# A change to a kernel

A Trainium2 kernel in raw Bass. Each change is traced through the code before it is run; then its result is given, and at the end why.

## The inputs

From the reference program:

~~~python
kernel_name = 'mk_xattn_ffn_d2_seqx_r4_91e8bc'
~~~

The reference program's inputs, by name, type and shape:

~~~text
x: float32 [4, 512, 512]
ctx_1024: float32 [4, 512, 256]
L0_xattn_in_proj_w: float32 [512, 256]
L0_xattn_conv_w: float32 [512, 1, 4]
L0_xattn_conv_b: float32 [512]
L0_xattn_x_proj_w: float32 [48, 512]
L0_xattn_dt_proj_w: float32 [512, 16]
L0_xattn_dt_proj_b: float32 [512]
L0_xattn_A_log: float32 [512, 16]
L0_xattn_D: float32 [512]
L0_ffn_Wr: float32 [512, 32]
L0_ffn_Wg: float32 [32, 512, 352]
L0_ffn_Wu: float32 [32, 512, 352]
L0_ffn_Wd: float32 [32, 352, 512]
L0_ffn_Wsg: float32 [512, 1408]
L0_ffn_Wsu: float32 [512, 1408]
L0_ffn_Wsd: float32 [1408, 512]
L0_ffn_Wse: float32 [512, 1]
L1_xattn_Wq: float32 [512, 512]
L1_xattn_bq: float32 [512]
L1_xattn_Wk: float32 [256, 512]
L1_xattn_bk: float32 [512]
L1_xattn_Wv: float32 [256, 512]
L1_xattn_bv: float32 [512]
L1_xattn_Wkv_dca: float32 [256, 1024]
L1_xattn_bkv_dca: float32 [1024]
L1_xattn_qn_w: float32 [32]
L1_xattn_qn_b: float32 [32]
L1_xattn_kn_w: float32 [32]
L1_xattn_kn_b: float32 [32]
L1_xattn_kn_dca_w: float32 [32]
L1_xattn_kn_dca_b: float32 [32]
L1_xattn_Wo: float32 [512, 512]
L1_xattn_bo: float32 [512]
L1_ffn_router_w: float32 [512, 32]
L1_ffn_router_bias: float32 [32]
L1_ffn_w_gate: float32 [32, 512, 256]
L1_ffn_w_up: float32 [32, 512, 256]
L1_ffn_w_down: float32 [32, 256, 512]
L1_ffn_sw_gate: float32 [512, 512]
L1_ffn_sw_up: float32 [512, 512]
L1_ffn_sw_down: float32 [512, 512]
~~~

## The kernel

This version passes the check below. Parts that the changes do not touch are left out, as marked.

~~~python
from contextlib import ExitStack
import numpy as np
import concourse.bass as bass
from concourse import mybir
F32 = mybir.dt.float32
BF16 = mybir.dt.bfloat16
I32 = mybir.dt.int32
ALU = mybir.AluOpType
ACT = mybir.ActivationFunctionType
AX_X = mybir.AxisListType.X
P = 128
B, S, H = 4, 512, 512
T = B * S
NT = T // P
TB = S // P
KH = H // P
# ... lines 17 to 19 left out
NST, RK, CONV = 16, 16, 4
XD = RK + 2 * NST
E = 32
F0, FS0, CAP, K0 = 352, 1408, 64, 4
F1, FS1, K1 = 256, 512, 8
# ... lines 25 to 32 stand in the diff
XW = H + 32
ROWS0 = 4
NH, HD = 16, 32
# ... lines 36 to 40 left out
ND = HG * DCA
SCALE = float(HD) ** -0.5
# ... lines 43 to 48 left out
def hold(eng, sem, value, held):
    eng.wait_ge(sem, value)
    eng.sem_inc(held, 1)
class Pools:
    def __init__(self, nc, ctx):
        self.nc, self.ctx, self.sems, self.from0 = nc, ctx, [], []
    def sb(self, name, shape, dt=F32):
        return self.ctx.enter_context(self.nc.sbuf_tensor(name, shape, dt))
# ... lines 57 to 64 left out
    def start_at_one(self):
        for i, s in enumerate(s for s in self.sems if s not in self.from0):
            (self.nc.gpsimd, self.nc.vector, self.nc.scalar, self.nc.sync)[i % 4].sem_inc(s, 1)
# ... lines 68 to 71 left out
def constants(nc, pl, c):
    c["ident"] = pl.sb("ident", [P, P])
    c["zeros"] = pl.sb("zeros", [P, P])
    c["ones_bf"] = pl.sb("ones_bf", [P, P], BF16)
# ... lines 76 to 82 stand in the diff
    with ExitStack() as ctx, nc.Block() as block:
# ... lines 84 to 90 stand in the diff
            pool.memset(tri_all[:, :], 1.0).then_inc(filled, 1)
            pool.memset(c["zeros"][:, :], 0.0).then_inc(filled, 1)
# ... lines 93 to 99 stand in the diff
            pool.affine_select(out=tri_all[:, :], in_=tri_all[:, :], compare_op=ALU.is_gt, fill=0.0,
                               base=0, pattern=[[1, P]], channel_multiplier=-1).then_inc(made, 1)
        @block.vector
        def _(dve):
            dve.wait_ge(made, 2)
            dve.wait_ge(filled, 7)
# ... lines 106 to 109 left out
            dve.tensor_copy(c["tile_no"][:, :], tile_i[:, :]).then_inc(cast, 1)
def mamba_stage(nc, pl0, c, I, D, x):
    with ExitStack() as ctx:
        pl = Pools(nc, ctx)
        ctx.callback(pl.clear)
        RING = 4
        HB = TB // 2
# ... lines 117 to 151 left out
        sem = {n: pl.sem0("m_" + n) for n in (
            "win", "weights", "xin", "ctxin", "pad", "aexp", "aneg", "diag", "inproj", "xpadc", "conv", "u", "xproj",
            "xdc", "bcout", "bcin0", "bcin1", "bcin2", "bcin3", "dtmm", "abs", "relu", "exp", "onep", "corr", "ln",
            "soft", "dtsum", "dt", "du", "dA", "dBu", "scan", "hc", "dterm", "sum", "stats", "ve", "rs", "nb", "gate", "yz",
            "tr", "xadd", "zfill", "tap", "tapped")}
# ... lines 157 to 159 left out
        half = lambda h: slice(h * HB, (h + 1) * HB)
# ... lines 161 to 163 left out
        with nc.Block() as block:
# ... lines 165 to 300 left out
                act.wait_ge(sem["pad"], 2)
# ... lines 302 to 350 left out
                dve.memset(xpad[:, :, 0:CONV - 1], 0.0).then_inc(sem["pad"], 1)
                dve.memset(dA[:, :, :, 0:1], 0.0).then_inc(sem["diag"], 1)
                dve.memset(one[:, :], 1.0).then_inc(sem["pad"], 1)
# ... lines 354 to 461 left out
            def _(pe):
# ... lines 463 to 499 left out
                def through(b):
                    if b > 0:
                        pe.wait_ge(sem["yz"], TB * b)
                    for t in range(TB):
                        i = pe.matmul(ps_y[:, t, :], d_diag[:, t, :], u[:, t, :], start=True, stop=False,
                                      skip_group_check=True)
                    i.then_inc(sem["dterm"], 1)
                def turned(b, ls):
                    for lt in ls:
# ... lines 509 to 515 left out
                        if b < B - 1:
                            pe.matmul(ps_w[:, lt % 2, :], c["ident"][:, :], x[:, b * TB + lt, :], start=True, stop=False,
                                      skip_group_check=True)
# ... lines 519 to 548 left out
                pe.wait_ge(sem["pad"], 2)
# ... lines 550 to 590 left out
    step(dve.tensor_tensor(gt, vals, kth, ALU.is_gt), wait=False)
    step(dve.tensor_tensor(eq, vals, kth, ALU.is_equal))
    step(dve.tensor_reduce(cnt, gt, AX_X, ALU.add), wait=False)
    step(dve.tensor_tensor_scan(cum.rearrange(flat), seg.rearrange(flat), eq.rearrange(flat), 0.0, ALU.mult, ALU.add))
    step(dve.tensor_tensor(cum, cum, bc(cnt, 2, W), ALU.add))
    step(dve.scalar_tensor_tensor(out=eq.rearrange(flat), in0=cum.rearrange(flat), scalar=float(k),
                                  in1=eq.rearrange(flat), op0=ALU.is_le, op1=ALU.mult))
    step(dve.tensor_tensor(gt, gt, eq, ALU.add))
def route_stage(nc, c, I, D, x, L, route, ahead=None, out=None):
    K, FS = (K0, FS0) if L == 0 else (K1, FS1)
    FC = FS // P
    NR = E + 1 if L == 0 else E
    R = f"r{L}_"
# ... lines 604 to 607 left out
    with ExitStack() as ctx:
        pl = Pools(nc, ctx)
        ctx.callback(pl.clear)
        sb = lambda n, shape, dt=F32: pl.sb(R + n, shape, dt)
# ... lines 612 to 614 left out
        wd = sb("wd", [P, FC, H])
# ... lines 616 to 632 left out
        else:
# ... lines 634 to 637 left out
            base = sb("base", [P, E])
# ... lines 639 to 649 left out
        token_i = sb("token_i", [P, NT], I32)
# ... lines 651 to 653 left out
        if L == 1:
            bias = route["bias"]
# ... lines 656 to 661 left out
            gcum = sb("gcum", [P, NT, GR])
            ones_e = sb("ones_e", [P, E])
            past = sb("past", [P, E])
# ... lines 665 to 672 stand in the diff
        ps_g = pl.ps(R + "ps_g", [P, 2, S])
        ps_u = pl.ps(R + "ps_u", [P, 2, S])
        ps_l = (ps_r, ps_p)
        lgT = [v[:, :, :].rearrange("p t e -> p (t e)") for v in (pos, sel)] if L == 0 else [sg[:, i, :] for i in range(2)]
        sem = {n: pl.sem(R + n) for n in (
            "win", "winfirst", "wdin", "wrin", "stats", "ve", "rs", "xn", "tr", "xnT", "logits", "lgT", "back", "lg", "centred", "score", "gate",
            "chain", "sel", "pos", "idx", "idx0", "g", "u", "sg", "h", "down", "xadd", "eid", "eidout", "iota", "ones", "seg", "xout", "ahead")}
# ... lines 680 to 687 left out
        with nc.Block() as block:
            @block.sync
            def _(sp):
# ... lines 691 to 695 left out
                sp.dma_start(wd[:, :, :], I[f"wsd{L}"].rearrange(tiled, p=P)).then_inc(sem["wdin"], 16)
                if L == 0:
# ... lines 698 to 701 left out
                    for b in range(B):
# ... lines 703 to 724 left out
                        if b == 2:
                            sp.wait_ge(sem["u"], 1 + B * FC)
                            load(A["row0"], D["xs0"][0:P, :])
                            tile_weights(I, W[1], 1, load)
                            for t in range(1, ROWS0):
                                load(route["xs"][:, t, :], D["xs0"][t * P:(t + 1) * P, :])
# ... lines 731 to 733 left out
                    sp.wait_ge(sem["ahead"], 1 + 16 * loads[0])
                else:
                    for a in range(2):
# ... lines 737 to 743 stand in the diff
                        sp.wait_ge(sem["xadd"], 1 + TB * (b + 1))
                        sp.dma_start(out[b * S:(b + 1) * S, :].rearrange("(t p) h -> p t h", p=P),
                                     x[:, b * TB:(b + 1) * TB, :]).then_inc(sem["xout"], 16)
                    sp.wait_ge(sem["eidout"], 1 + 16)
                    sp.wait_ge(sem["ahead"], 1 + 48 * AHEAD)
                    sp.wait_ge(sem["xout"], 1 + 16 * (B + 2))
            @block.gpsimd
            def _(pool):
# ... lines 752 to 760 left out
                pool.iota(token_i[:, :], [[P, NT]], base=1, channel_multiplier=1).then_inc(sem["iota"], 1)
# ... lines 762 to 781 left out
            def _(act):
                def turned(b):
                    for t in range(b * TB, (b + 1) * TB):
                        act.wait_ge(sem["tr"], 1 + t + 1)
                        act.activation(xnT[:, b, :, (t % TB) * P:(t % TB + 1) * P],
                                       ps_t[:, t % 2, :].rearrange("p (k s) -> p k s", s=P), ACT.Copy).then_inc(sem["xnT"], 1)
                def row_logits(b):
# ... lines 789 to 792 left out
                    act.activation(lgT[b % 2][0:top, :], ps_l[b % 2][0:top, :], ACT.Copy).then_inc(sem["lgT"], 1)
                def scores(b):
                    act.wait_ge(sem["back"], 1 + b + 1)
                    back = ps_l[b % 2][:, 0:TB * NR].rearrange("p (t e) -> p t e", e=NR)
                    if L == 0:
                        act.activation(lgs[:, b * TB:(b + 1) * TB, :], back, ACT.Copy).then_inc(sem["lg"], 1)
# ... lines 799 to 827 left out
            def _(dve):
                done = [0]
                def step(ins, wait=True):
                    ins.then_inc(sem["chain"], 1)
                    done[0] += 1
                    if wait:
                        dve.wait_ge(sem["chain"], 1 + done[0])
                    return ins
                def pause():
                    dve.sem_inc(c["held"], 1)
# ... lines 838 to 865 left out
                        dve.wait_ge(sem["down"], 1 + TB * b)
                    dve.tensor_tensor(h[:, f, :], ps_u[:, f % 2, :], sg[:, f % 2, :], ALU.mult)\
                       .then_inc(sem["h"], 1)
                def slots_of(b, base1, between=None):
# ... lines 870 to 888 left out
                    for j in range(TB):
                        step(dve.tensor_tensor(hit[:, j, :, :], hit[:, j, :, :], bc(weight[:, j, :], 1, K), ALU.mult),
                             wait=j == TB - 1)
# ... lines 892 to 916 left out
                        dve.wait_ge(sem["down"], 1 + TB * b + j + 1)
# ... lines 918 to 934 left out
                dve.wait_ge(sem["iota"], 1 + 1)
                step(dve.tensor_copy(xn[:, :, XU - 1], token_i[:, :]), wait=False)
# ... lines 937 to 943 left out
                else:
                    four = sb_[:, :, :].rearrange("p t (g i) -> p (t g) i", i=GR // 2)
                    for half in (range(0, NT // 2), range(NT // 2, NT)):
                        dve.wait_ge(sem["lg"], 1 + (half[-1] + 1) // TB)
# ... lines 948 to 951 left out
                        step(dve.tensor_tensor(mx01, four[:, gat, 0], four[:, gat, 1], ALU.max), wait=False)
                        step(dve.tensor_tensor(mn01, four[:, gat, 0], four[:, gat, 1], ALU.min), wait=False)
                        step(dve.tensor_tensor(mx23, four[:, gat, 2], four[:, gat, 3], ALU.max), wait=False)
# ... lines 955 to 957 left out
                        step(dve.tensor_tensor(mn23, mx01, mx23, ALU.min), wait=False)
# ... lines 959 to 969 left out
                step(dve.tensor_copy(selb[:, :, :], sel[:, :, :]), wait=False)
                step(dve.tensor_copy(by_expert(chosen), sel[:, :, :]))
                step(dve.tensor_tensor_scan(so_far, seg_t[:, :, :].rearrange("p e t -> p (e t)"), chosen, 0.0, ALU.mult, ALU.add))
                step(dve.tensor_copy(allb[:, :], by_expert(so_far)[:, NT - 1, :]), wait=False)
# ... lines 974 to 983 left out
                step(dve.tensor_copy(pos[:, :, :].rearrange("p t e -> p (t e)"), ps_p[:, :]))
                if L == 0:
# ... lines 986 to 1006 stand in the diff
                    slots_of(0, base1, lambda: product(0, FIRST + 2))
                    dve.wait_ge(sem["gate"], 1 + 1)
# ... lines 1009 to 1042 left out
            def _(pe):
                if L == 0:
                    pe.wait_ge(sem["wrin"], 1 + 16)
                def turn(b):
# ... lines 1047 to 1053 left out
                def logits(b):
# ... lines 1055 to 1057 left out
                    for k in range(KH):
                        if L == 0:
                            i = pe.matmul(ps_l[b % 2][0:NR, :], wr[:, k, :], xnT[:, b, k, :], start=k == 0, stop=k == KH - 1)
                        else:
                            i = pe.matmul(ps_l[b % 2][k * E:(k + 1) * E, :], wr[:, k, :], xnT[:, b, k, :], start=True, stop=True,
                                          skip_group_check=True, tile_position=(0, k * E))
# ... lines 1064 to 1091 left out
                def down(b):
# ... lines 1093 to 1098 left out
                        i.then_inc(sem["down"], 1)
# ... lines 1100 to 1151 left out
            "wd": tile[:, 2 * g:2 * g + 6 * H].rearrange("p (e c n) -> p e c n", e=2, c=3)}
# ... lines 1153 to 1159 left out
def expert_stage0(nc, c, I, D, x, A, first, xs):
    FR = F0 - 2 * P
    TILES = E // 2
    RING = 3
    XR = ROWS0
    HR = 3
# ... lines 1166 to 1172 left out
    with ExitStack() as ctx:
        pl = Pools(nc, ctx)
        ctx.callback(pl.clear)
        W = first + [tile_views(pl.sb("e0_w2", [P, NT * XW]))]
        row = lambda t: A["row0"] if t == 0 else xs[:, t % XR, :]
        row_there = lambda eng, t: eng.wait_ge(row_in[t % XR], 16 * (t // XR))
        xsT = pl.sb("e0_xsT", [P, 2, KH, P])
        sg = pl.sb("e0_sg", [P, F0])
        h = pl.sb("e0_h", [P, 2, F0])
        hT = pl.sb("e0_hT", [P, 2, 3, P])
        yo = pl.sb("e0_yo", [P, RING, H])
        slot_i = pl.sb("e0_sloti", [P, TILES], I32)
        slot1 = pl.sb("e0_slot1", [P, TILES])
        spare_i = pl.sb("e0_sparei", [P, 1], I32)
        spare1 = pl.sb("e0_spare1", [P, 1])
# ... lines 1188 to 1190 left out
        pad = pl.sb("e0_pad", [P, 2, 1])
        row_f = pl.sb("e0_rowf", [P, 2, 1])
        dest = pl.sb("e0_dest", [P, RING, 1], I32)
# ... lines 1194 to 1203 left out
        ps_g = pl.ps("e0_psg", [P, 512])
        ps_u = pl.ps("e0_psu", [P, 512])
        ps_h = pl.ps("e0_psh", [P, 512])
        ps_o = pl.ps("e0_pso", [P, 2, 512])
        ps_a = pl.ps("e0_psa", [P, 2, 512])
        sem = {n: pl.sem0("e0_" + n) for n in (
            "in0", "in1", "in2", "row0", "row1", "row2", "row3", "hin", "maskin", "tr", "xsT", "g", "u", "sg", "h", "htr", "hT",
            "down", "yo", "out", "preset", "iota", "named", "chosen", "rowed", "dest", "const", "ctxd", "meaned", "centred",
            "full0", "full1", "free0", "free1", "cent", "sq", "var", "rstd", "hn", "scaled", "mixed", "kdm")}
# ... lines 1213 to 1225 left out
        with nc.Block() as block:
# ... lines 1227 to 1233 left out
                        sp.wait_ge(sem["down"], t - RING + 1)
                        sp.wait_ge(sem["dest"], t - RING + 1)
# ... lines 1236 to 1247 left out
                pool.iota(slot_i[:, :], [[P, TILES]], base=1, channel_multiplier=1).then_inc(sem["iota"], 1)
                pool.iota(spare_i[:, :], [[1, 1]], base=T + 1, channel_multiplier=1).then_inc(sem["iota"], 1)
# ... lines 1250 to 1256 left out
                                   pattern=[[0, 1]], channel_multiplier=1).then_inc(sem["iota"], 1)
# ... lines 1258 to 1265 left out
                    pool.wait_ge(sem["yo"], t + 1)
# ... lines 1267 to 1299 left out
                    act.wait_ge(sem["down"], t + 1)
# ... lines 1301 to 1303 left out
                    act.wait_ge(sem["dest"], t + 1)
                    act.activation(yo[:, t % RING, :], ps_o[:, t % 2, :], ACT.Copy, scale=wrow[:, t % RING, :]).then_inc(sem["yo"], 1)
# ... lines 1306 to 1342 left out
                    dve.tensor_copy(xsT[:, t % 2, :, :], ps_x[:, :].rearrange("p (k s) -> p k s", s=P)).then_inc(sem["xsT"], 1)
# ... lines 1344 to 1346 left out
                    dve.tensor_copy(hT[0:FR, t % 2, 2, :], ps_h[0:FR, 2 * P:3 * P]).then_inc(sem["hT"], 1)
# ... lines 1348 to 1357 left out
                        dve.wait_ge(sem["yo"], t - RING + 1)
# ... lines 1359 to 1368 left out
                    dve.tensor_tensor(dest[:, q, :], row_f[:, t % 2, :], which[:, :], ALU.add).then_inc(sem["dest"], 1)
# ... lines 1370 to 1427 left out
                dve.wait_ge(sem["iota"], 3)
# ... lines 1429 to 1465 left out
            def _(pe):
                half = lambda z: slice(z * CAP, (z + 1) * CAP)
# ... lines 1468 to 1472 left out
                        pe.wait_ge(sem["xsT"], t)
# ... lines 1474 to 1476 left out
                def up(t):
                    pe.wait_ge(sem["xsT"], t + 1)
# ... lines 1479 to 1481 left out
                    for ps, w, name in ((ps_g, "wg", "g"), (ps_u, "wu", "u")):
                        if t > 0:
                            pe.wait_ge(sem["sg"] if name == "g" else sem["h"], t)
                        for k in range(KH):
                            for z in range(2):
                                i = pe.matmul(ps[half(z), 0:F0], xsT[:, t % 2, k, half(z)], W[t % RING][w][:, z, k, :],
                                              start=k == 0, stop=k == KH - 1, tile_position=(0, z * CAP),
                                              skip_group_check=True)
# ... lines 1490 to 1493 left out
                        pe.wait_ge(sem["hT"], t)
# ... lines 1495 to 1497 left out
                def down(t):
                    pe.wait_ge(sem["hT"], t + 1)
                    if t >= 2:
                        pe.wait_ge(sem["yo"], t - 1)
# ... lines 1502 to 1505 left out
                    i.then_inc(sem["down"], 1)
# ... lines 1507 to 1557 left out
def expert_weights(sp, I, W, e, s, sem):
    for a, name in ((0, "wg1"), (1, "wu1")):
        sp.dma_start(W["wgu"][:, s, :, a * F1:(a + 1) * F1], I[name][bass.ds(e, 1), :, :]
                     .rearrange("o (p k) f -> p (o k) f", k=KH)).then_inc(sem, 16)
    sp.dma_start(W["wd"][:, s, :, :], I["wd1"][bass.ds(e, 1), :, :]
                 .rearrange("o (p c) n -> p (o c) n", c=F1 // P)).then_inc(sem, 16)
def expert_stage1(nc, c, I, D, x, ends, W, out):
    with ExitStack() as ctx:
        pl = Pools(nc, ctx)
        ctx.callback(pl.clear)
        NW = F1 // P
        RING = RING1
        OUT = 2 * RING
        assert E % RING == 0
        assert AHEAD == RING - 1
        wgu, wd = W["wgu"], W["wd"]
        assert OUT == 2 * RING
        GROUPS = -(-NTILE1 // RING)
        DQ = 32
        NQ = P // DQ
        RECW = 2 * K1 + 1
        xs = pl.sb("e1_xs", [P, 2, RING * NQ, P])
        rec = pl.sb("e1_rec", [P, 2, RING, XW - H])
        xsT = pl.sb("e1_xsT", [P, 2, KH, P])
        sg = pl.sb("e1_sg", [P, 2, F1])
# ... lines 1583 to 1622 stand in the diff
                def refill(e, q):
                    last = sp.value_load(ends[0:1, bass.ds(e, 1)], min_val=0, max_val=NTILE1)
                    hold(sp, sem["down"], 1 + last, c["held"])
                    s = (q + RING - 1) % RING
                    expert_weights(sp, I, W, e + RING - 1, s, landed[s])
                with sp.Fori(0, E // RING - 1) as i:
                    for q in range(RING):
                        announce(q, i)
                        refill(i * RING + q, q)
                for q in range(RING):
                    announce(q, E // RING - 1)
                    if q == 0:
                        refill(E - RING, 0)
# ... lines 1636 to 1660 stand in the diff
                    for q in range(OUT):
# ... lines 1662 to 1669 stand in the diff
                    act.wait_ge(sem["gu"], 1 + t + 1)
                    act.wait_ge(sem["h"], 1 + t)
                    act.activation(sg[:, q % 2, :], ps_g[:, q % 2, 0:F1], ACT.Silu).then_inc(sem["sg"], 1)
                def empty(t, q, first=False):
                    act.wait_ge(sem["down"], 1 + t + 1)
                    if not first:
                        act.wait_ge(sem["added"], 1 + t - OUT + 1)
                    act.wait_ge(sem["dest"], 1 + t + 1)
                    act.activation(yo[:, q % OUT, :], ps_o[:, q % 2, :], ACT.Copy, scale=wrow[:, q % OUT, :])\
                       .then_inc(sem["yo"], 1)
                def load_rows(row0, r):
                    for a in range(NQ):
                        act.dma_start(xs[a * DQ:(a + 1) * DQ, r, :, :],
                                      D["xs1"][bass.ds(row0, RING * P), a * P:(a + 1) * P].rearrange("(s j) c -> j s c", j=DQ))\
                           .then_inc(rows_in[r], 16)
# ... lines 1685 to 1690 stand in the diff
                        load_rows((t + RING + 2) * P, q // RING)
                    if q % RING == 1:
                        hold(act, sem["dest"], 1 + t - 1, c["held"])
                        load_rec((t + RING - 1) * P, 1 - q // RING)
# ... lines 1695 to 1723 stand in the diff
                def turned_rows(t, q, n, first=False):
                    if q % RING == 0:
                        dve.wait_ge(rows_in[q // RING % 2], 16 * NQ * n)
                    if not first:
                        dve.wait_ge(sem["gu"], 1 + t - 1)
                    part = slice(q % RING * NQ, (q % RING + 1) * NQ)
                    dve.transpose(xsT[:, q % 2, :, :].rearrange("p k (s j) -> p k s j", j=DQ),
                                  xs[:, q // RING % 2, part, :].rearrange("p s (i k) -> p k s i", k=KH)).then_inc(sem["xsT"], 1)
                def turned_hidden(t, q):
                    dve.wait_ge(sem["htr"], 1 + t + 1)
                    dve.tensor_copy(hT[:, q % 2, :, :], ps_h[:, q % 2, 0:NW * P].rearrange("p (c s) -> p c s", s=P))\
                       .then_inc(sem["hT"], 1)
# ... lines 1736 to 1756 stand in the diff
                        t = i * OUT + q
                        if not (last and q == REST - 1):
                            turned_rows(t + 1, q + 1, i + (q + 1) // OUT + 1)
                        if not (first and q == 0):
# ... lines 1761 to 1776 stand in the diff
                a_round(TURNS - 1, last=True)
                turned_hidden(NTILE1 - 1, REST - 1)
# ... lines 1779 to 1792 stand in the diff
                    for a in range(NW):
# ... lines 1794 to 1806 stand in the diff
                        t = i * RING + q
                        e = expert_of(t)
# ... lines 1809 to 1811 left out
                        if not (first and q == 0):
                            down(t - 1, q + RING - 1, first and q == 1)
                pe.wait_ge(sem["ids"], 1 + 16)
# ... lines 1815 to 1817 left out
                a_round(ROUNDS - 1, last=True)
                turn_hidden(NTILE1 - 1, LAST - 1)
                down(NTILE1 - 1, LAST - 1)
def attention_stage(nc, c, I, D, x, A, ln1, wr1, bias1):
# ... lines 1822 to 1864 left out
    with ExitStack() as ctx:
        pl = Pools(nc, ctx)
        ctx.callback(pl.clear)
        sb = lambda n, shape, dt=F32: pl.sb("a_" + n, shape, dt)
        HR = 3
# ... lines 1870 to 1901 left out
        sem = {n: pl.sem0("a_" + n) for n in (
            "win", "wvin", "ctx0", "ctx1", "summed", "meaned", "vefirst", "rsfirst",
            "stats", "ve", "rs", "xn", "full0", "full1", "free0", "free1", "cent", "sq", "var", "root", "rstd", "hn",
            "sdmax", "sdsub", "sdexp", "sdsum", "sdinv",
            "pd", "zfill", "s1", "max", "s2", "exp", "add", "acc", "recip", "scaledo", "bias", "last", "lastve", "lastrs", "router")}
# ... lines 1907 to 1922 left out
        with nc.Block() as block:
# ... lines 1924 to 1988 left out
                            .then_inc(sem["add"], 1)
# ... lines 1990 to 1992 left out
                        pool.wait_ge(sem["add"], TB * G + a + 1)
# ... lines 1994 to 2306 left out
                    dve.bn_stats(st1[:, j, :], x[:, b * TB + j, :]).then_inc(sem["last"], 1)
                def spread(b):
                    dve.wait_ge(sem["last"], 2 * TB * b + TB)
                    for j in range(TB):
                        dve.bn_aggr(ln1[:, b * TB + j, 0:2], st1[:, j, :]).then_inc(sem["last"], 1)
                    dve.wait_ge(sem["last"], 2 * TB * (b + 1))
# ... lines 2313 to 2460 left out
            def _(pe):
# ... lines 2462 to 2574 left out
                def total(b, g):
# ... lines 2576 to 2580 left out
                    for part in range(2):
                        for hh in range(HG):
# ... lines 2583 to 2586 left out
                            m = pe.matmul(ps[hh * HD:(hh + 1) * HD, at, :], w, src, start=part == 0, stop=part == 1,
                                          skip_group_check=True, tile_position=(0, hh * HD))
                    done(m, name)
                def weigh(b, g):
# ... lines 2591 to 2596 left out
                    for a in range(TB):
                        top = keys_in(a)
                        for hh in range(HG):
                            col = (g * HG + hh) * HD
                            m = pe.matmul(ps[hh * HD:(hh + 1) * HD, at, :], v[0:top, a, col:col + HD],
                                          pt[0:top, (TB * G + a) % SLOTS, hh, :], start=a == 0, stop=a == TB - 1,
                                          skip_group_check=True, tile_position=(0, hh * HD))
                    done(m, name)
                def weigh_d(b, g):
                    name = ("DC", b, g)
                    at = room(name)
                    half = slice(ND * (b % 2), ND * (b % 2) + ND)
# ... lines 2609 to 2725 left out
def program(nc, I, out, upto=9):
    with ExitStack() as ctx:
        pl = Pools(nc, ctx)
        D = {"bc": nc.dram_tensor("bc_rows", (B * 2 * NST, S), F32).ap(),
# ... lines 2730 to 2736 stand in the diff
        mamba_stage(nc, pl, c, I, D, x)
        scat0 = pl.sb("scat0", [P, NT, K0], I32)
        ln1 = pl.sb("ln1", [P, NT, 3])
        wr1 = pl.sb("wr1", [P, KH, E])
        bias1 = pl.sb("bias1", [P, E])
        with ExitStack() as held:
            shared = Pools(nc, held)
            xnT0 = shared.sb("r0_xnT", [P, B, KH, S])
            A = attention_tiles(shared, xnT0, x)
            with ExitStack() as early:
                held0 = Pools(nc, early)
                tile0 = held0.sb("e0_w0", [P, NT * XW])
                wide = held0.sb("r0_wgu", [P, 2 * KH * FS0])
                first = [tile_views(tile0), tile_views(wide[:, 0:NT * XW])]
                xs0 = wide[:, NT * XW:NT * XW + ROWS0 * XW].rearrange("p (t w) -> p t w", t=ROWS0)
                route0 = {"scat": scat0, "xnT": xnT0, "A": A, "W": first, "xs": xs0,
                          "wg": wide[:, 0:KH * FS0].rearrange("p (k n) -> p k n", k=KH),
# ... lines 2754 to 2761 left out
        if upto >= 5:
            route1 = {"ln": ln1, "wr": wr1, "bias": bias1, "scat": pl.sb("scat1", [P, NT, K1], I32), "ends": pl.sb("ends", [1, 1 + E], I32)}
            W = {"wgu": pl.sb("e1_wgu", [P, RING1, KH, 2 * F1]), "wd": pl.sb("e1_wd", [P, RING1, F1 // P, H])}
# ... lines 2765 to 2769 left out
        with nc.Block() as block:
            @block.sync
            def _(sp):
                sp.dma_start(out[0:T, :].rearrange("(t p) h -> p t h", p=P), x[:, :, :]).then_inc(stored, 16)
# ... lines 2774 to 2810 left out
~~~

## The check

Each version is built for the chip and then run in the instruction-level simulator with its race detector on. The run must end, and the outputs must be finite and agree with the reference within bounds. A version can fail by a data race, a semaphore race, a deadlock, NaN or inf, wrong values, a read of memory that it has not written, or a refusal by the build. The simulator fills memory that was never written with NaN and refuses most reads of bytes that still belong to an earlier tile.

## Change 1, to the kernel above

~~~diff
--- before.py
+++ after.py
@@ -25,8 +25,10 @@
 GR, GSEL = 8, 4
 ROUTED = 2.5
 NSLOT0 = E * CAP
-NTILE1 = (T * K1 + E * (P - 1)) // P
-NSLOT1 = (NTILE1 + 1) * P
+HALF = P // 2
+NHALF1 = (T * K1 + E * (HALF - 1)) // HALF
+NTILE1 = (NHALF1 + 1) // 2
+NSLOT1 = NTILE1 * P
 SKIP = 1 << 20
 RING1 = 4
 AHEAD = RING1 - 1
@@ -76,7 +78,7 @@
     c["before_bf"] = pl.sb("before_bf", [P, P], BF16)
     c["slot0"] = pl.sb("slot0", [P, E])
     c["stack"] = pl.sb("stack", [P, E])
-    c["tile_no"] = pl.sb("tile_no", [P, 2])
+    c["tile_no"] = pl.sb("tile_no", [P, 3])
     c["minus_half"] = pl.sb("minus_half", [P, E])
     made, filled, cast = pl.sem("const_made"), pl.sem("const_filled"), pl.sem("const_cast")
     c["held"] = pl.sem("held")
@@ -84,7 +86,7 @@
         own = lambda name, shape, dt=F32: ctx.enter_context(nc.sbuf_tensor(name, shape, dt))
         tri_all = own("tri_all", [P, P])
         idx_i = own("idx_i", [P, E], I32)
-        tile_i = own("tile_i", [P, 2], I32)
+        tile_i = own("tile_i", [P, 3], I32)
         @block.gpsimd
         def _(pool):
             pool.memset(c["ident"][:, :], 0.0).then_inc(filled, 1)
@@ -93,7 +95,7 @@
             pool.memset(c["ones_bf"][:, :], 1.0).then_inc(filled, 1)
             pool.memset(c["minus_half"][:, :], -0.5).then_inc(filled, 1)
             pool.iota(idx_i[:, :], [[CAP, E]], base=1, channel_multiplier=0).then_inc(filled, 1)
-            pool.iota(tile_i[:, :], [[1, 2]], base=0, channel_multiplier=2).then_inc(filled, 1)
+            pool.iota(tile_i[:, :], [[1, 3]], base=0, channel_multiplier=3).then_inc(filled, 1)
             pool.wait_ge(filled, 7)
             pool.affine_select(out=c["ident"][:, :], in_=c["ident"][:, :], compare_op=ALU.not_equal, fill=1.0,
                                base=0, pattern=[[-1, P]], channel_multiplier=1).then_inc(made, 1)
@@ -665,8 +667,8 @@
             ti = sb("ti", [P, E], I32)
             tf = sb("tf", [P, E])
             tcum = sb("tcum", [P, E])
-            te = sb("te", [P, 2])
-            tei = sb("tei", [P, 2], I32)
+            te = sb("te", [P, 3])
+            tei = sb("tei", [P, 3], I32)
         ps_t = pl.ps(R + "ps_t", [P, 2, S])
         ps_r = pl.ps(R + "ps_r", [P, 512])
         ps_p = pl.ps(R + "ps_p", [P, 512])
@@ -737,7 +739,7 @@
                         sp.dma_start(out[T + a * P:T + (a + 1) * P, :].rearrange("p (a z) -> p a z", z=P),
                                      bc(c["zeros"][:, :], 1, H // P)).then_inc(sem["xout"], 16)
                     sp.wait_ge(sem["eid"], 1 + 1)
-                    sp.dma_start(D["expert"].rearrange("(p a) o -> p (a o)", a=2), tei[:, :]).then_inc(sem["eidout"], 16)
+                    sp.dma_start(D["expert"].rearrange("(p a) o -> p (a o)", a=3), tei[:, :]).then_inc(sem["eidout"], 16)
                     for e in range(AHEAD):
                         expert_weights(sp, I, ahead, e, e, sem["ahead"])
                     for b in range(B):
@@ -986,21 +988,23 @@
                     base1 = c["slot0"]
                 else:
                     step(dve.memset(ones_e[:, :], 1.0), wait=False)
-                    step(dve.tensor_scalar(tf[:, :], ps_r[:, 0:E], 1.0, float(P - 1), ALU.max, ALU.add))
+                    step(dve.tensor_scalar(tf[:, :], ps_r[:, 0:E], 1.0, float(HALF - 1), ALU.max, ALU.add))
                     step(dve.tensor_copy(ti[:, :], tf[:, :]))
-                    step(dve.tensor_scalar(ti[:, :], ti[:, :], 7, None, ALU.arith_shift_right))
+                    step(dve.tensor_scalar(ti[:, :], ti[:, :], 6, None, ALU.arith_shift_right))
                     step(dve.tensor_copy(tf[:, :], ti[:, :]))
                     step(dve.tensor_tensor_scan(tcum[:, :], ones_e[:, :], tf[:, :], 0.0, ALU.mult, ALU.add))
-                    step(dve.tensor_copy(route["ends"][0:1, 1:], tcum[0:1, :]), wait=False)
                     step(dve.memset(route["ends"][0:1, 0:1], 0), wait=False)
                     step(dve.tensor_tensor(base[:, :], tcum[:, :], tf[:, :], ALU.subtract))
-                    step(dve.tensor_scalar(base[:, :], base[:, :], float(P), 1.0, ALU.mult, ALU.add))
+                    step(dve.tensor_scalar(base[:, :], base[:, :], float(HALF), 1.0, ALU.mult, ALU.add))
                     base1 = base
                 if L == 1:
                     first_slots(base1)
-                    for a in range(2):
+                    for a in range(3):
                         step(dve.tensor_scalar(past[:, :], tcum[:, :], c["tile_no"][:, a:a + 1], None, ALU.is_le))
                         step(dve.tensor_reduce(te[:, a:a + 1], past[:, :], AX_X, ALU.add))
+                    step(dve.tensor_scalar(tf[0:1, :], tcum[0:1, :], 1.0, None, ALU.add))
+                    step(dve.tensor_copy(ti[0:1, :], tf[0:1, :]))
+                    step(dve.tensor_scalar(route["ends"][0:1, 1:], ti[0:1, :], 1, None, ALU.arith_shift_right), wait=False)
                     step(dve.tensor_scalar(te[:, :], te[:, :], float(E - 1), None, ALU.min))
                     dve.tensor_copy(tei[:, :], te[:, :]).then_inc(sem["eid"], 1)
                 if L == 0:
@@ -1583,40 +1587,43 @@
         h = pl.sb("e1_h", [P, 2, F1])
         hT = pl.sb("e1_hT", [P, 2, NW, P])
         yo = pl.sb("e1_yo", [P, OUT, H])
-        ids = pl.sb("e1_ids", [1, NTILE1], I32)
+        cgu = pl.sb("e1_cgu", [P, 2, KH, 2 * F1])
+        cd = pl.sb("e1_cd", [P, 2, NW, H])
+        ids = pl.sb("e1_ids", [1, 2 * NTILE1], I32)
         slot_i = pl.sb("e1_sloti", [P, NTILE1], I32)
         slot1 = pl.sb("e1_slot1", [P, NTILE1])
         spare_i = pl.sb("e1_sparei", [P, 2], I32)
         spare1 = pl.sb("e1_spare1", [P, 2])
-        apart = pl.sb("e1_apart", [1, NTILE1], I32)
-        after_i = pl.sb("e1_afteri", [1, NTILE1 + 1], I32)
-        after = pl.sb("e1_after", [1, NTILE1], I32)
+        apart = pl.sb("e1_apart", [1, 2 * NTILE1], I32)
+        after_i = pl.sb("e1_afteri", [1, 2 * NTILE1], I32)
+        after = pl.sb("e1_after", [1, 2 * NTILE1], I32)
+        token = pl.sb("e1_token", [HALF, 2, RING * 2, 2])
         mine = pl.sb("e1_mine", [P, 2, K1])
         wrow = pl.sb("e1_wrow", [P, OUT, 1])
-        pad = pl.sb("e1_pad", [P, 2, 1])
-        dest = pl.sb("e1_dest", [P, OUT, 1], I32)
+        pad = pl.sb("e1_pad", [HALF, 2, 2])
+        dest = pl.sb("e1_dest", [HALF, OUT, 2], I32)
         ps_g = pl.ps("e1_psg", [P, 2, 512])
         ps_h = pl.ps("e1_psh", [P, 2, 512])
         ps_o = pl.ps("e1_pso", [P, 2, 512])
         sem = {n: pl.sem("e1_" + n) for n in ("ids", "w0", "w1", "w2", "w3", "ready", "xsT", "gu", "sg", "h",
                                               "htr", "hT", "down", "yo", "added", "preset", "iota", "named", "chosen", "dest",
-                                              "apart", "after")}
+                                              "apart", "after", "cgu", "cd")}
         landed = [sem[f"w{s}"] for s in range(RING)]
         rows_in = [pl.sem0(f"e1_rows{r}") for r in range(2)]
         rec_in = [pl.sem0(f"e1_rec{r}") for r in range(2)]
         out_of = [pl.sem0(f"e1_out{lane}") for lane in range(2)]
-        assert NTILE1 % 2 == 1 and OUT % 2 == 0
+        half = lambda s: slice(s * HALF, (s + 1) * HALF)
         ROUNDS = -(-NTILE1 // RING)
         LAST = NTILE1 - (ROUNDS - 1) * RING
-        assert 1 < LAST < RING
+        assert 1 < LAST <= RING
         TURNS = -(-NTILE1 // OUT)
         REST = NTILE1 - (TURNS - 1) * OUT
-        assert 1 < REST < OUT
+        assert 1 < REST <= OUT and NTILE1 % RING == 0
         pl.start_at_one()
         with nc.Block() as block:
             @block.sync
             def _(sp):
-                sp.dma_start(ids[0:1, :], D["expert"][0:NTILE1, :].rearrange("n o -> o n")).then_inc(sem["ids"], 16)
+                sp.dma_start(ids[0:1, :], D["expert"][0:2 * NTILE1, :].rearrange("n o -> o n")).then_inc(sem["ids"], 16)
                 def announce(s, turn):
                     hold(sp, landed[s], 1 + 48 * (turn + (1 if s >= AHEAD else 0)), c["held"])
                     sp.sem_inc(sem["ready"], 1)
@@ -1636,25 +1643,29 @@
             @block.gpsimd
             def _(pool):
                 pool.iota(slot_i[:, :], [[P, NTILE1]], base=1, channel_multiplier=1).then_inc(sem["iota"], 1)
-                pool.iota(spare_i[:, :], [[P, 2]], base=T + 1, channel_multiplier=1).then_inc(sem["iota"], 1)
-                pool.iota(after_i[:, :], [[16, (NTILE1 + 1) // 2], [16, 2]], base=-16, channel_multiplier=0).then_inc(sem["iota"], 1)
+                pool.iota(spare_i[:, :], [[HALF, 2]], base=T + 1, channel_multiplier=1).then_inc(sem["iota"], 1)
+                pool.iota(after_i[:, :], [[16, NTILE1], [16, 2]], base=-16, channel_multiplier=0).then_inc(sem["iota"], 1)
                 pool.wait_ge(sem["after"], 1 + 1)
                 def add(t, q, turn):
-                    same = 8 * OUT * turn + 16 * (q // 2)
-                    head = isinstance(turn, int) and turn == 0
+                    head = isinstance(turn, int) and turn == 0 and q == 0
+                    landed_before = 16 * OUT * turn + 16 * q
                     hold(pool, sem["yo"], 1 + t + 1, c["held"])
-                    if head and q < 3:
-                        before = 16 if q > 0 else None
-                    else:
-                        before = pool.value_load(after[0:1, bass.ds(t, 1)], min_val=16, max_val=16 * NTILE1)
-                    if before is not None:
-                        hold(pool, out_of[1 - q % 2], before, c["held"])
-                    if not (head and q < 2):
-                        hold(pool, out_of[q % 2], same, c["held"])
-                        pool.sem_inc(sem["added"], 1)
-                    pool.indirect_dma_start(out[:, :], bass.IndirectOffsetOnAxis(dest[:, q, 0:1], 0), yo[:, q, :], None,
-                                            bounds_check=T + 2 * P - 1, oob_is_err=True, compute_op=ALU.add)\
-                        .then_inc(out_of[q % 2], 16)
+                    for s in range(2):
+                        if head and s == 0:
+                            before = None
+                        elif (head and s == 1) or (isinstance(turn, int) and turn == 0 and q == 1 and s == 0):
+                            before = 16
+                        else:
+                            before = pool.value_load(after[0:1, bass.ds(2 * t + s, 1)], min_val=16, max_val=16 * NTILE1)
+                        if before is not None:
+                            hold(pool, out_of[1 - s], before, c["held"])
+                        if not head:
+                            hold(pool, out_of[s], landed_before, c["held"])
+                            if s == 1:
+                                pool.sem_inc(sem["added"], 1)
+                        pool.indirect_dma_start(out[:, :], bass.IndirectOffsetOnAxis(dest[:, q, s:s + 1], 0), yo[half(s), q, :], None,
+                                                bounds_check=T + 2 * P - 1, oob_is_err=True, compute_op=ALU.add)\
+                            .then_inc(out_of[s], 16)
                 for q in range(OUT):
                     add(q, q, 0)
                 with pool.Fori(1, TURNS - 1) as i:
@@ -1662,8 +1673,8 @@
                         add(i * OUT + q, q, i)
                 for q in range(REST):
                     add((TURNS - 1) * OUT + q, q, TURNS - 1)
-                pool.wait_ge(out_of[0], 16 * (NTILE1 // 2 + 1))
-                pool.wait_ge(out_of[1], 16 * (NTILE1 // 2))
+                pool.wait_ge(out_of[0], 16 * NTILE1)
+                pool.wait_ge(out_of[1], 16 * NTILE1)
             @block.scalar
             def _(act):
                 def gate(t, q):
@@ -1685,6 +1696,13 @@
                 def load_rec(row0, r):
                     act.dma_start(rec[:, r, :, 0:RECW], D["xs1"][bass.ds(row0, RING * P), H:H + RECW]
                                   .rearrange("(u p) w -> p u w", p=P)).then_inc(rec_in[r], 16)
+                    act.dma_start(token[:, r, :, :], D["xs1"][bass.ds(row0, RING * P), H + 2 * K1:H + RECW + 1]
+                                  .rearrange("(v p) w -> p v w", p=HALF)).then_inc(rec_in[r], 16)
+                def copied(t, q):
+                    e = act.value_load(ids[0:1, bass.ds(2 * t + 1, 1)], min_val=0, max_val=E - 1)
+                    hold(act, sem["ready"], 1 + e + 1, c["held"])
+                    act.activation(cgu[:, q % 2, :, :], wgu[:, bass.ds(e % RING, 1), :, :].rearrange("p o k n -> p (o k) n"),
+                                   ACT.Copy).then_inc(sem["cgu"], 1)
                 def reload(t, q):
                     if q % RING == RING - 2:
                         hold(act, sem["xsT"], 1 + t + 2, c["held"])
@@ -1695,29 +1713,38 @@
                 for r in range(2):
                     load_rows(r * RING * P, r)
                     load_rec(r * RING * P, r)
+                act.wait_ge(sem["ids"], 1 + 16)
+                copied(0, 0)
+                copied(1, 1)
                 for t in range(OUT):
                     gate(t, t)
                     if t > 1:
                         reload(t, t)
                     if t > 0:
                         empty(t - 1, t - 1, first=True)
+                    copied(t + 2, t)
                 gate(OUT, 0)
                 empty(OUT - 1, OUT - 1, first=True)
+                copied(OUT + 2, 0)
                 for q in range(1, OUT):
                     gate(OUT + q, q)
                     reload(OUT + q, q)
                     empty(OUT + q - 1, q - 1)
+                    copied(OUT + q + 2, q)
                 with act.Fori(2, TURNS - 1) as i:
                     for q in range(OUT):
                         gate(i * OUT + q, q)
                         reload(i * OUT + q, q)
                         empty(i * OUT + q - 1, q + OUT - 1)
+                        copied(i * OUT + q + 2, q)
                 for q in range(REST):
                     t = (TURNS - 1) * OUT + q
                     gate(t, q)
                     if q == 1:
                         reload(t, q)
                     empty(t - 1, q + OUT - 1)
+                    if q < REST - 2:
+                        copied(t + 2, q)
                 empty(NTILE1 - 1, REST - 1)
             @block.vector
             def _(dve):
@@ -1736,21 +1763,29 @@
                 def product(t, q):
                     dve.wait_ge(sem["sg"], 1 + t + 1)
                     dve.tensor_tensor(h[:, q % 2, :], ps_g[:, q % 2, F1:], sg[:, q % 2, :], ALU.mult).then_inc(sem["h"], 1)
+                def copied(t, q):
+                    e = dve.value_load(ids[0:1, bass.ds(2 * t + 1, 1)], min_val=0, max_val=E - 1)
+                    hold(dve, sem["ready"], 1 + e + 1, c["held"])
+                    if not (isinstance(t, int) and t < 2):
+                        dve.wait_ge(sem["down"], 1 + t - 1)
+                    dve.tensor_copy(cd[:, q % 2, :, :], wd[:, bass.ds(e % RING, 1), :, :].rearrange("p o k n -> p (o k) n"))\
+                       .then_inc(sem["cd"], 1)
                 def addressed(t, q, n):
                     row = rec[:, q // RING, q % RING, :]
+                    word = token[:, q // RING, q % RING * 2:q % RING * 2 + 2, 0]
                     if q % RING == 0:
-                        dve.wait_ge(rec_in[q // RING], 16 * n)
+                        dve.wait_ge(rec_in[q // RING], 32 * n)
                     if not (isinstance(t, int) and t < OUT):
                         dve.wait_ge(sem["yo"], 1 + t - OUT + 1)
                         dve.wait_ge(sem["added"], 1 + t - OUT + 1)
                     dve.scalar_tensor_tensor(out=mine[:, q % 2, :], in0=row[:, K1:2 * K1], scalar=slot1[:, bass.ds(t, 1)],
                                              in1=row[:, 0:K1], op0=ALU.is_equal, op1=ALU.mult).then_inc(sem["named"], 1)
-                    dve.scalar_tensor_tensor(out=pad[:, q % 2, :], in0=row[:, 2 * K1:RECW], scalar=0.0,
-                                             in1=spare1[:, q % 2:q % 2 + 1], op0=ALU.is_equal, op1=ALU.mult)\
+                    dve.scalar_tensor_tensor(out=pad[:, q % 2, :], in0=word, scalar=0.0,
+                                             in1=spare1[0:HALF, :], op0=ALU.is_equal, op1=ALU.mult)\
                        .then_inc(sem["named"], 1)
                     dve.wait_ge(sem["named"], 1 + 2 * (t + 1))
                     dve.tensor_reduce(wrow[:, q, :], mine[:, q % 2, :], AX_X, ALU.add).then_inc(sem["chosen"], 1)
-                    dve.scalar_tensor_tensor(out=dest[:, q, 0:1], in0=pad[:, q % 2, :], scalar=-1.0, in1=row[:, 2 * K1:RECW],
+                    dve.scalar_tensor_tensor(out=dest[:, q, :], in0=pad[:, q % 2, :], scalar=-1.0, in1=word,
                                              op0=ALU.add, op1=ALU.add).then_inc(sem["dest"], 1)
                 def a_round(i, first=False, last=False):
                     for q in range(REST if last else OUT):
@@ -1761,16 +1796,19 @@
                             turned_hidden(t - 1, q + OUT - 1)
                         product(t, q)
                         addressed(t, q, i + 1)
+                        if not (last and q == REST - 1):
+                            copied(t + 1, q + 1)
                 dve.wait_ge(sem["iota"], 1 + 3)
                 dve.tensor_copy(slot1[:, :], slot_i[:, :]).then_inc(sem["preset"], 1)
                 dve.tensor_copy(spare1[:, :], spare_i[:, :]).then_inc(sem["preset"], 1)
                 dve.wait_ge(sem["ids"], 1 + 16)
-                dve.tensor_tensor(apart[:, 1:], ids[:, 1:], ids[:, 0:NTILE1 - 1], ALU.not_equal).then_inc(sem["apart"], 1)
+                dve.tensor_tensor(apart[:, 1:], ids[:, 1:], ids[:, 0:2 * NTILE1 - 1], ALU.not_equal).then_inc(sem["apart"], 1)
                 dve.wait_ge(sem["apart"], 1 + 1)
-                dve.scalar_tensor_tensor(out=after[:, 1:], in0=apart[:, 1:], scalar=16.0, in1=after_i[:, 1:NTILE1],
+                dve.scalar_tensor_tensor(out=after[:, 1:], in0=apart[:, 1:], scalar=16.0, in1=after_i[:, 1:],
                                          op0=ALU.mult, op1=ALU.add).then_inc(sem["after"], 1)
                 dve.wait_ge(sem["preset"], 1 + 2)
                 turned_rows(0, 0, 1, first=True)
+                copied(0, 0)
                 a_round(0, first=True)
                 with dve.Fori(1, TURNS - 1) as i:
                     a_round(i)
@@ -1779,14 +1817,17 @@
             @block.tensor
             def _(pe):
                 def expert_of(t):
-                    e = pe.value_load(ids[0:1, bass.ds(t, 1)], min_val=0, max_val=E - 1)
+                    e = pe.value_load(ids[0:1, bass.ds(2 * t, 1)], min_val=0, max_val=E - 1)
                     hold(pe, sem["ready"], 1 + e + 1, c["held"])
                     return e
                 def up(t, q, e):
                     pe.wait_ge(sem["xsT"], 1 + t + 1)
+                    pe.wait_ge(sem["cgu"], 1 + t + 1)
                     for k in range(KH):
-                        j = pe.matmul(ps_g[:, q % 2, :], xsT[:, q % 2, k, :], wgu[:, bass.ds(e % RING, 1), k, :],
-                                      start=k == 0, stop=k == KH - 1)
+                        for s in range(2):
+                            w = cgu[:, q % 2, k, :] if s else wgu[:, bass.ds(e % RING, 1), k, :]
+                            j = pe.matmul(ps_g[half(s), q % 2, :], xsT[:, q % 2, k, half(s)], w, start=k == 0, stop=k == KH - 1,
+                                          tile_position=(0, s * HALF), skip_group_check=True)
                     j.then_inc(sem["gu"], 1)
                 def turn_hidden(t, q):
                     pe.wait_ge(sem["h"], 1 + t + 1)
@@ -1794,13 +1835,16 @@
                         j = pe.transpose(ps_h[:, q % 2, a * P:(a + 1) * P], h[:, q % 2, a:F1:NW], c["ident"][:, :])
                     j.then_inc(sem["htr"], 1)
                 def down(t, q, first=False):
-                    e = pe.value_load(ids[0:1, bass.ds(t, 1)], min_val=0, max_val=E - 1)
+                    e = pe.value_load(ids[0:1, bass.ds(2 * t, 1)], min_val=0, max_val=E - 1)
                     pe.wait_ge(sem["hT"], 1 + t + 1)
+                    pe.wait_ge(sem["cd"], 1 + t + 1)
                     if not first:
                         pe.wait_ge(sem["yo"], 1 + t - 1)
                     for a in range(NW):
-                        j = pe.matmul(ps_o[:, q % 2, :], hT[:, q % 2, a, :], wd[:, bass.ds(e % RING, 1), a, :],
-                                      start=a == 0, stop=a == NW - 1)
+                        for s in range(2):
+                            w = cd[:, q % 2, a, :] if s else wd[:, bass.ds(e % RING, 1), a, :]
+                            j = pe.matmul(ps_o[half(s), q % 2, :], hT[:, q % 2, a, half(s)], w, start=a == 0, stop=a == NW - 1,
+                                          tile_position=(0, s * HALF), skip_group_check=True)
                     j.then_inc(sem["down"], 1)
                 def a_round(i, first=False, last=False):
                     for q in range(LAST if last else RING):
@@ -2730,7 +2774,7 @@
              "xs0": nc.dram_tensor("slots_in0", (NSLOT0, XW), F32).ap(),
              "xs1": nc.dram_tensor("slots_in1", (NSLOT1, XW), F32).ap(),
              "x0": nc.dram_tensor("x_after0", (2 * (T + P), H), F32).ap(),
-             "expert": nc.dram_tensor("tile_expert", (2 * P, 1), I32).ap()}
+             "expert": nc.dram_tensor("tile_expert", (3 * P, 1), I32).ap()}
         c = {}
         x = pl.sb("x_resid", [P, NT, H])
         constants(nc, pl, c)
~~~

### Trace

1. Hunks in order.
- Constants: HALF = 64, NHALF1 = 18400 // 64 = 287, NTILE1 = 144 (was 159), NSLOT1 = 18432 (was 20480).
- `tile_no`, `tile_i` and its iota grow to 3 columns; so do `te`, `tei` and the view of `D["expert"]`, now 3·128 rows.
- Router: expert counts become half-tile counts (shift 6), `base` uses HALF, and `ends` is written later from `tcum + 1 >> 1`.
- Expert stage: new `cgu`, `cd`, `token`; `ids`, `apart`, `after_i` and `after` doubled; `pad` and `dest` reshaped to 64 partitions; new semaphores `cgu`, `cd`.
- Pool `add` issues two scatter-adds per tile, lane = half.
- ScalarE and VectorE gain `copied`; `addressed` reads `token`; PE `up` and `down` run two column tiles.

2. Router numbers. A count of 0 gives max 1, +63 = 64, >>6 = 1. A count of 65 gives 128 >> 6 = 2. The sum is at most 287, within 288. `base` = (tcum − tf)·64 + 1 is read from `tf` before `tf[0:1, :]` is overwritten, with a waiting step between. Half j = 3p + a matches iota multiplier 3 and the view `(p a)`, a=3. The id is the number of `tcum <= j`, clipped to 31. The operands of the `ends` shift are int32, as in the shift by 6. `ends[e]` = ceil(halves through expert e−1, over 2), which includes a tile shared with the next expert.

3. Loop counts. ROUNDS = 36, LAST = 4; TURNS = 18, REST = 8. Both relaxed asserts hold, and 144 % 4 = 0. Is any load past row 18432? The last row load is at t = 134: (134+6)·128, tiles 140..143. The last record load is at t = 137: (137+3)·128, the same tiles. In the final turn only q == 1 reloads, so nothing asks for tile 144.

4. Space: `cgu` is 2·4·512·4 = 16384 bytes and `cd` 8192. The large visible tiles of this stage are x 32 KiB, wgu 32, wd 16, xs 16, yo 16, cgu 16, cd 8, and roughly 20 more in small ones. That is near 160 KiB of about 208, so no shortage is in sight.

5. Record and token. `token[:, r, :, :]` takes 512 rows as 8 halves of 64 partitions, 2 columns, H+16 and H+17, inside XW = H+32. Both DMAs add 16 to `rec_in[r]`, and the wait is `32 * n`, a full sum. The next load into r follows `dest` of that group's last tile (t = 137 waits for tiles through 135). Column H+17 is copied but never used; whether the zero fill of `xs1` covers it lies in omitted lines. `word` is [64, 2], `spare1[0:HALF, :]` is [64, 2], and `pad` and `dest` match. Spare rows are T + 64s + p, disjoint for neighbouring halves and within the bound T + 255.

6. Scatter order. For half j = 2t+s, `after_i` = −16 + 16t + 16s. j=1 waits 16 on lane 0 and j=2 waits 16 on lane 1. j=3 loads 16 or 32; j=287 loads 2288 or 2304. With s=0 and a new expert, lane 1 must hold 16t: all its earlier adds. With s=1 and a new expert, lane 0 must hold 16(t+1). With the same expert only j−1 may be in flight, whose tokens are disjoint. The lane's own wait, 16t, leaves one DMA in flight per semaphore, which the Trainium skill's DMA page asks for ("Why a DMA increments its semaphore by 16"). The end waits are 16·144 on each lane, equal to the issues.

7. `added`: the first increment comes at t=1, s=1, after lane 0 ≥ 16 (at s=0) and lane 1 ≥ 16. So k increments mean that tiles 0..k−1 landed in both halves. `empty(8)` waits for 1+1, so tile 0 has left `yo[0]`.

8. ScalarE copies: tiles 0 and 1 first; then t+2 for 0..7 (2..9), 10, 11..17, the loop from 18 to 137, and the tail 138..143. That is 144 in all. Overwriting `cgu[q%2]` for t+2 follows `gate(t)`, which waits `gu` ≥ 1+t+1, so `up(t)` has read it. VectorE: 0, then t+1 up to 143; `cd` parity is guarded by `down` ≥ 1+t−1, covering t−2. `ids` is awaited on both engines before the first `value_load`.

9. Can SP overwrite a slot that a copy still reads? The slot of expert e−1 is refilled after `down` ≥ 1+ends[e]. That down came after `cd` and `cgu` of the same tile through the PE's waits, and the ceiling includes the shared tile. Ordered.

10. PSUM. `ps_g[half(s), q % 2, :]` is one 2 KiB bank, with s=0 in quadrants 0–1 and s=1 in quadrants 2–3. The Trainium skill's PSUM page says that `first_mm` clears only the quadrants written, and that different column tiles may use one bank together. The interleaved k loop therefore keeps both sums. Output partition 64 matches `tile_position=(0, 64)`, and K is 128. `ps_o` is the same.

11. Does the lookahead deadlock? SP announces expert e only after `refill(e-1)`, which holds for all tiles of e−2. ScalarE's `copied(t+2)` reads half 2t+5 before `gate(t+1)`, so only down(t), halves ≤ 2t+1, can be complete. If e starts at 2t+5, e−2 ends at 2t+4−n, n being the halves of e−1, so n ≥ 3 is required. VectorE's `copied(t+1)` reads half 2t+3 with down(t−1) available: 2t+2−n ≤ 2t−1, again n ≥ 3. The PE's `expert_of(t)` needs n ≥ 2. An interior expert with at most 128 tokens could therefore hang the kernel at some parities, where the old code stood any count.

12. Do the inputs reach that? The mean is 16384/32 = 512 tokens, 8 halves. Falling to 128 needs a strong skew, and the input generator is not printed. With n=8: e−2 ends at 2t−4 for e at 2t+5, and down(t) covers it. down(t) itself needs `cd(t)`, `sg(t)` and `hT(t)`, none behind ScalarE's copy of t+2. The first trips: expert 1 is announced without waiting on any down, expert 2 after expert 0, so copies 0 and 1 pass.

13. Omitted readers of NSLOT1 or NTILE1, such as the zero fill of `xs1`, cannot be judged; 144 tiles still divide by 16 and by 4.

14. Weighing: slots, lanes, counts and quadrants agree. The riskiest new access is the ScalarE and VectorE copy out of the weight ring, closed by `hold(..., sem["ready"], 1 + e + 1, ...)` before it and by the ceiling in `ends` after it. The leading residual risk is a hang on a sparsely used expert, then a fill in unseen lines. The forecast is that the version should pass.

Verdict before the run: it passes the check (chance of passing: 73 in 100).

### Result

The version deadlocked.

~~~text
DeadlockException: Deadlock detected!
simulate(): machine quiescent with 10 timeline(s) still parked — deadlock:
  Core 0: ACT waits for SP, SP waits for PE, PE waits for DVE, DVE waits for ACT.
  The program has branches, so an instruction said to be still to come may never run.
  Core 0: ACT is stuck at I-15329 (EventSemaphore, just before kernel.py:1704): e1_ready (Sem109) is 30 and must be >= 31. SP I-13523 (EventSemaphore, just after kernel.py:1566) would add 1, but comes 5 instructions after I-13517, where SP is stuck; 2 more instructions would add to it.
  Core 0: SP is stuck at I-13517 (EventSemaphore, just before kernel.py:1564): e1_down (Sem116) is 119 and must be >= 120. PE I-17056 (Matmult, kernel.py:1846) adds 1 on each pass of its loop, and PE is stuck in that loop at I-17257; 8 more instructions would add to it.
  Core 0: PE is stuck at I-17257 (Matmult, kernel.py:1835): e1_h (Sem113) is 119 and must be >= 120. DVE I-15964 (TensorTensor, kernel.py:1765) adds 1 on each pass of its loop, and DVE is stuck in that loop at I-16285; 15 more instructions would add to it.
  Core 0: DVE is stuck at I-16285 (TensorTensor, kernel.py:1765): e1_sg (Sem112) is 119 and must be >= 120. ACT I-15043 (Activation, kernel.py:1683) adds 1 on each pass of its loop, and ACT is stuck in th
~~~

## Trying a fix

Step 11 found it. ACT needs expert 29 (`e1_ready` 30 of 31); SP, stuck at `e1_down` 119 of 120, withholds it. A repair must make each expert available for any counts: announce expert e+3 after `refill(e)`, not after three more refills.

~~~diff
--- before.py
+++ after.py
@@ -1633,12 +1633,12 @@
                     s = (q + RING - 1) % RING
                     expert_weights(sp, I, W, e + RING - 1, s, landed[s])
+                for s in range(AHEAD):
+                    announce(s, 0)
                 with sp.Fori(0, E // RING - 1) as i:
                     for q in range(RING):
-                        announce(q, i)
                         refill(i * RING + q, q)
-                for q in range(RING):
-                    announce(q, E // RING - 1)
-                    if q == 0:
-                        refill(E - RING, 0)
+                        announce((q + RING - 1) % RING, i + (q + RING - 1) // RING)
+                refill(E - RING, 0)
+                announce(RING - 1, E // RING - 1)
             @block.gpsimd
             def _(pool):
~~~

Announcements stay at 3 + 28 + 1 = 32. Expert e now needs only the tiles of e−4. With one half per expert, VectorE at half 2t+3 needs half 2t−1, in tile t−1, and ScalarE at half 2t+5 needs 2t+1, in tile t; both downs can finish. Each landing wait still precedes that slot's next refill. The PE order in left-out lines and later faults, such as unfilled tail rows, remain risks, but a pass is likely. Chance of passing: 80 in 100.

The patched version passed the check.

The pass confirms that the early announcement clears this ring on these inputs. It does not test every count, and the patched version was not run on a chip. The patch cures the fault and keeps the lookahead. It adds one ordering: SP now waits for expert e+3 to land before the next refill, so the loads of two refills are no longer in flight together. "three more refills" is wrong: before the patch, `refill(e+1)` and `refill(e+2)`, two more, stood in between.

## Why change 1 failed

A wait may rest only on work that can finish without anything the waiting engine does after that wait, at the smallest count the code allows. `ALU.max` sets that at one half per expert. Before the change only the PE asked, for one expert per tile, so e−2 had ended by tile t−2, whose `down` was already issued. The rule comes from the code; the waits are real semaphores, so a chip would hang too.

The trace in hindsight. Step 11 derived the fault correctly. Step 12 went wrong. It set this aside with "The mean is 16384/32 = 512 tokens, 8 halves. Falling to 128 needs a strong skew", then tested only n = 8. Its last claim, "so copies 0 and 1 pass", also holds only for larger counts: `copied(1, 1)` reads half 3 before `gate(0)`, and if experts 0 and 1 own three halves or fewer together, that half belongs to expert 2 or later, whose announcement waits on a `down` that stands behind `gate(0)`. The patched version removes that wait too. An average bounds no single expert, and step 2 had already found that a count of 0 gives one half. Step 11 itself noted that "the old code stood any count"; losing that property in a data-dependent router should have outweighed the guess. Step 14 rightly said that the `ready` hold keeps the copy from reading too early. The same line is where ScalarE hangs, and the forecast of a pass that follows it was wrong. The other counts checked, in steps 3, 6 and 9, agree with the code.

To carry over. When a change makes an engine wait earlier for a resource that is released by later work, derive the smallest count per resource that keeps it moving (here, halves per expert) and compare it with the minimum the code enforces, not with the mean.
